# A change to a kernel

A Trainium2 kernel in raw Bass. Each change is traced through the code before it is run; then its result is given, and at the end why.

## The inputs

The reference program's inputs, by name, type and shape:

~~~text
x: float32 [16, 56, 128]
ctx_1024: float32 [16, 1500, 128]
fside_SxS2_0: float32 [56, 1500]
L0_attn_Wq: float32 [128, 128]
L0_attn_Wk: float32 [128, 128]
L0_attn_Wv: float32 [128, 128]
L0_attn_Wo: float32 [128, 128]
L0_xattn_W_q: float32 [128, 1024]
L0_xattn_W_k: float32 [128, 1024]
L0_xattn_W_v: float32 [128, 1024]
L0_xattn_W_out: float32 [1024, 128]
L0_xattn_b_out: float32 [128]
L0_ffn_gate_w: float32 [128, 8]
L0_ffn_w1: float32 [8, 128, 512]
L0_ffn_w2: float32 [8, 512, 128]
L1_attn_wq_c: float32 [128]
L1_attn_wq_b: float32 [128]
L1_attn_wk_c: float32 [128]
L1_attn_wk_b: float32 [128]
L1_attn_wv_c: float32 [128]
L1_attn_wv_b: float32 [128]
L1_attn_wo_c: float32 [128]
L1_attn_wo_b: float32 [128]
L1_xattn_W_q: float32 [128, 128]
L1_xattn_b_q: float32 [128]
L1_xattn_W_k: float32 [128, 128]
L1_xattn_b_k: float32 [128]
L1_xattn_W_v: float32 [128, 128]
L1_xattn_b_v: float32 [128]
L1_xattn_W_o: float32 [128, 128]
L1_xattn_b_o: float32 [128]
L1_ffn_Wg: float32 [128, 8]
L1_ffn_bg: float32 [8]
L1_ffn_Wt: float32 [128, 1]
L1_ffn_bt: float32 [1]
L1_ffn_W1: float32 [8, 128, 512]
L1_ffn_b1: float32 [8, 512]
L1_ffn_W2: float32 [8, 512, 128]
L1_ffn_b2: float32 [8, 128]
~~~

## The kernel

This version passes the check below. Parts that the changes do not touch are left out, as marked.

~~~python
import math
import numpy as np
import concourse.bass as bass
from concourse import mybir
from contextlib import ExitStack
B, S, D = 16, 56, 128
NTOK = B * S
HALF = NTOK // 2
QTOK = NTOK // 4
HB = B // 2
NH = 16
HQ = NH * S
NT = HQ // 128
HD = D // NH
XD = 64
S2 = 1500
KC = 125
NC = S2 // KC
KB = 500
NKB = S2 // KB
E = 8
FF = 512
NF = FF // 128
CAP = 2 * S // E
EPS = 1e-5
THRESHOLD = 0.125
TROWS = (128, 2 * S)
GROUPS = ((4, 3), (4, 4))
# ... lines 29 to 37 stand in the diff
    ctx = ExitStack()
    with ctx:
        def sb(name, shape, dt=fp32):
            return ctx.enter_context(nc.sbuf_tensor(name, shape, dt))
        def sem(name):
            return ctx.enter_context(nc.semaphore(name))
        ident = sb("ident", [128, 128])
        ones = sb("ones", [128, 128])
        mean_w = sb("mean_w", [128, 128])
        eps = sb("eps", [128, 1])
        head_mask = sb("head_mask", [128, NH])
        batch_mask = sb("batch_mask", [128, B])
# ... lines 50 to 59 stand in the diff
        xa_bv = sb("xa_bv", [128, D])
        gate_w = [sb(f"gate_w{l}", [128, WCOLS]) for l in range(2)]
        gate_b = sb("gate_b", [S, WCOLS])
        b1 = sb("b1", [128, 2, E * NF])
# ... lines 64 to 79 stand in the diff
        def halved(rows, cols):
            at = hl_taken[0]
            hl_taken[0] += cols
            assert hl_taken[0] <= HL_COLS, hl_taken
            return HL[0:rows, at:at + cols]
        kH, kL, qH, qL = ([halved(128, n) for i in range(2)] for n in (S2, S2, HQ, HQ))
        vH, vL = (halved(128, NC * 128).rearrange("p (c d) -> p c d", c=NC) for i in range(2))
        pH, pL = ([halved(128, 512) for i in range(3)] for i in range(2))
        bias_rows = halved(128, S2)
# ... lines 89 to 95 stand in the diff
        q_quad_diag = [halved(3 * QUAD, HQ) for i in range(2)]
        hl_taken = [0]
        xn_hl = [halved(128, NTOK) for i in range(2)]
# ... lines 99 to 109 left out
        taken = [0]
        def carve(rows, cols):
            at = taken[0]
            taken[0] += cols
            assert taken[0] <= B * HQ
            return QO_flat[0:rows, at:at + cols]
# ... lines 116 to 122 left out
        taken = [NTOK]
# ... lines 124 to 134 left out
        taken = [0]
# ... lines 136 to 140 left out
        gate_stat = carve(S, 4 * B).rearrange("p (k b) -> p k b", k=4)
        gT = carve(128, S)
        work, work2 = carve(128, 64), carve(128, 64)
# ... lines 144 to 154 stand in the diff
        def two(bank):
            return PS[:, bank:bank + 2, 0:HALF]
        def half_of(x, h):
# ... lines 158 to 165 stand in the diff
        ln_mean, ln_centred, ln_squared, ln_var, ln_std, ln_inv, ln_spread, xn_ready = (
            sem(n) for n in ("ln_mean", "ln_centred", "ln_squared", "ln_var", "ln_std", "ln_inv", "ln_spread",
                             "xn_ready"))
        dve_step = sem("dve_step")
        pool_step = sem("pool_step")
# ... lines 171 to 182 stand in the diff
        ld_w = [[sem(f"ld_w{l}{i}") for i in range(2)] for l in range(2)]
        class Chain:
            def __init__(self):
                self.count = 0
            def link(self, eng, ins):
# ... lines 188 to 194 stand in the diff
            else:
                pe.wait_ge(x_ready, n)
# ... lines 197 to 202 stand in the diff
                    mm = nc.tensor.matmul(PS[32 * j:32 * j + 32, 2, 0:QTOK], mean_w[:, 0:32],
                                          SQ[:, j * QTOK:(j + 1) * QTOK], start=True, stop=True)
# ... lines 205 to 229 left out
        def wait_past(eng, signal, b, back):
            if not isinstance(b, int) or b >= back:
                eng.wait_ge(signal, b - (back - 1))
        def live(b):
            return not isinstance(b, int) or 0 <= b < B
        def rounds(eng, step):
# ... lines 236 to 240 left out
            for i in range(B - 2, B + 2):
                step(i, i % 2)
        def self_tensor(pe, l, n):
# ... lines 244 to 259 stand in the diff
                wait_past(pe, m["sub"], b, 2)
                pe.wait_ge(m["diag"], b + 1)
                for j in range(NT):
                    mm = nc.tensor.matmul(PS[:, p, j * S:(j + 1) * S], q_diag[p][:, j * 128:(j + 1) * 128],
                                          k_all[:, bass.ds(b * S, S)], start=True, stop=True)
                mm.then_inc(m["scores"], 1)
# ... lines 266 to 276 left out
            def values(b, p):
                for j in range(4):
                    r = slice(32 * j, 32 * j + 32)
                    mm = nc.tensor.matmul(PS[r, 6 + p, 0:4 * S], v_now[p][:, r],
                                          sm_pT[p][:, j * 4 * S:(j + 1) * 4 * S], start=True, stop=True)
                mm.then_inc(m["pv"], 1)
# ... lines 283 to 301 left out
        def self_gpsimd(pool, l):
            m = sa[l]
            def diagonal(b, p):
                wait_past(pool, m["scores"], b, 2)
                q = q_all[:, bass.ds(b * S, S)].rearrange("p (a q) -> p a q", a=1)
                nc.gpsimd.tensor_tensor(
                    q_diag[p][:, :].rearrange("p (h q) -> p h q", h=NH), q.broadcast_to([128, NH, S]),
                    head_mask[:, :].rearrange("p (h a) -> p h a", a=1).broadcast_to([128, NH, S]),
                    ALU.mult).then_inc(m["diag"], 1)
# ... lines 311 to 321 stand in the diff
                for k in range(2):
                    diagonal(i + k, k)
        def self_scalar(act, l):
            m = sa[l]
            def exps(b, p):
                act.wait_ge(m["sub"], b + 1)
                wait_past(act, m["norm"], b, 2)
                nc.scalar.activation(sm_d[p][:, :, :], sm_d[p][:, :, :], ACT.Exp).then_inc(m["exp"], 1)
# ... lines 330 to 400 left out
            def normalise(b, p):
                dve.wait_ge(m["exp"], b + 1)
                chain.link(dve, nc.vector.tensor_reduce(stat(p, 1), sm_d[p][:, :, :], AX, ALU.add))
                chain.link(dve, nc.vector.reciprocal(stat(p, 2), stat(p, 1)))
                wait_past(dve, m["tr"], b, 2)
                nc.vector.tensor_tensor(sm_p[p].rearrange("p (j s) -> p j s", j=8)[:, 0:NT, 0:S],
                                        sm_d[p][:, :, :], spread(stat(p, 2)), ALU.mult)\
                    .then_inc(m["norm"], 1)
# ... lines 409 to 424 left out
        def fold_tensor(pe):
            pe.wait_ge(ld_fold, 16 * 4)
            for k in range(8):
# ... lines 428 to 434 left out
                mm.then_inc(fold_mm, 1)
# ... lines 436 to 445 stand in the diff
            nc.vector.tensor_copy(bias_sel, s)
            chain.link(dve, nc.vector.tensor_copy(bias_rows, f))
            nc.vector.tensor_tensor(bias_rows[64:128, :], f[64:128, :], bias_rows[64:128, :].bitcast(fp32),
                                    ALU.subtract).then_inc(bias_split, 1)
# ... lines 450 to 459 left out
        def cross_tensor(pe, l, n):
            m = xa[l]
            tiles = sum(GROUPS[l])
            def project(b, par, piece):
# ... lines 464 to 496 left out
                wait_past(pe, m["exp"], NKB * (tiles * b + s) + j, NKB)
# ... lines 498 to 510 left out
                    pe.wait_ge(m["exp"], NKB * (tiles * b + (GA if g == 0 else tiles)))
# ... lines 512 to 644 left out
            product(B - 1, 1, 1, NC - 2)
            product(B - 1, 1, 1, NC - 1)
# ... lines 647 to 652 stand in the diff
                for h in range(parts):
                    if l == 0:
# ... lines 655 to 659 left out
            mm.then_inc(m["out"], 1)
# ... lines 661 to 674 stand in the diff
                if len(x.shape) == 3:
                    o = o.rearrange("p (a b) -> p a b", a=1)
                return o.broadcast_to(list(x.shape))
            def link(ins):
                ins.then_inc(pool_step, 1)
                pool_count[0] = pool_count[0] + 1
                steps[0] += 1
                pool.wait_ge(pool_step, pool_count[0])
            def halve(hi, lo, x, last):
                link(nc.gpsimd.tensor_tensor(hi, x, once(x), ALU.mult))
                nc.gpsimd.tensor_tensor(lo, x, hi.bitcast(fp32), ALU.subtract).then_inc(last, 1)
            def queries(b, par):
                wait_past(pool, m["scores"], NKB * tiles * b, NKB * tiles + 1)
                if l == 0:
                    nc.gpsimd.tensor_copy(qH[par], QO_flat[:, bass.ds(b * HQ, HQ)]).then_inc(m["qh"], 1)
                else:
# ... lines 691 to 696 left out
                    dst = q_quad_diag[par].rearrange("p (g j c) -> p g j c", g=2, j=4)
                    for g in range(2):
                        ins = nc.gpsimd.tensor_tensor(dst[:, g, :, :], by_tile[:, g, :, :],
                                                      once(by_tile[:, g, :, :]), ALU.mult)
                    link(ins)
                    for g in range(2):
                        low = slice(QUAD, 2 * QUAD)
                        ins = nc.gpsimd.tensor_tensor(dst[low, g, :, :], by_tile[low, g, :, :],
                                                      dst[low, g, :, :].bitcast(fp32), ALU.subtract)
                    ins.then_inc(m["q"], 1)
                    pool.wait_ge(m["q"], b + 1)
            def keys(b, par):
# ... lines 709 to 726 stand in the diff
                    wait_past(pool, m["pv"], 2 * NC * b + 4 * i, 9)
                    c = slice(4 * i, 4 * i + 4)
# ... lines 729 to 757 left out
            def load(b):
                if l == 0:
                    wait_past(sp, m["kspl"], b, 1)
                else:
                    wait_past(sp, m["vmm"], 3 * b, 1)
                sp.dma_start(ctxT[:, :], t["ctx_T"][bass.ds(b, 1), :, :].rearrange("a p n -> (a p) n"))\
                    .then_inc(ld_k[l], 16)
                if l == 0:
                    wait_past(sp, m["vspl"], 3 * b, 1)
                    sp.dma_start(ctxV[0:KC, :, :],
                                 t["ctx_1024"][bass.ds(b, 1), :, :].rearrange("a (c p) d -> (a p) c d", p=KC))\
                        .then_inc(ld_v, 16)
# ... lines 770 to 776 left out
        def cross_scalar(act, l):
            m = xa[l]
            tiles = sum(GROUPS[l])
            if l == 0:
                for h in range(0, NH, 2):
                    act.wait_ge(m["qp"], h + 1)
                    for a in range(2):
                        ins = nc.scalar.activation(
# ... lines 785 to 796 stand in the diff
                at = 2 * NC * b + NC * g + k
                n = TROWS[l] * GROUPS[l][g]
                act.wait_ge(m["tr"], at + 1)
                wait_past(act, m["pv"], at, 3)
# ... lines 801 to 806 left out
            def exps(b, s, j):
                g = 0 if s < GA else 1
                if j == 0:
                    act.wait_ge(m["mx"], tiles * b + s + 1)
# ... lines 811 to 868 left out
        def cross_vector(dve, l, chain):
# ... lines 870 to 887 left out
            def values(b, par, piece):
                dve.wait_ge(m["vmm"], 3 * b + piece + 1)
                if piece == 0:
                    wait_past(dve, m["pv"], 2 * NC * b, 2 * NC + 1)
                nc.vector.tensor_tensor(
                    vals[par][0:KC, 4 * piece:4 * piece + 4, :],
                    PS[0:KC, 7, :].rearrange("p (c d) -> p c d", c=4),
                    xa_bv[0:KC, :].rearrange("p (a d) -> p a d", a=1).broadcast_to([KC, 4, D]),
                    ALU.add).then_inc(m["vev"], 1)
# ... lines 897 to 899 left out
                    dve.wait_ge(m["scores"], NKB * (tiles * b + s) + j + 1)
# ... lines 901 to 905 left out
                wait_past(dve, m["exp"], NKB * (tiles * b + s) + NKB - 1, NKB * tiles)
# ... lines 907 to 920 left out
                    nc.vector.tensor_copy(pT[k % 3][0:KC, 0:n], PS[0:KC, 3 + k % 2, 0:n]).then_inc(m["trc"], 1)
# ... lines 922 to 924 left out
                dve.wait_ge(m["exp"], NKB * (tiles * b + GA * g + size))
# ... lines 926 to 940 left out
                nc.vector.tensor_tensor(dst, PS[:, 5 + g, 0:n], inv_cols[:, 0:n], ALU.mult).then_inc(m["norm"], 1)
# ... lines 942 to 947 left out
            def queries(b, par, part):
                dve.wait_ge(m["qh"], b + 1)
                n = HQ // 2
                c = slice(part * n, part * n + n)
                nc.vector.tensor_tensor(qL[par][:, c], QO_flat[:, bass.ds(b * HQ + part * n, n)],
                                        qH[par][:, c].bitcast(fp32), ALU.subtract).then_inc(m["q"], 1)
# ... lines 954 to 988 left out
            dve.wait_ge(m["out"], 1)
# ... lines 990 to 995 stand in the diff
            pe.wait_ge(xn_ready, 2 * n + 2)
            if l == 0:
                pe.wait_ge(ld_ffn, 16 * FFN_LOADS)
# ... lines 999 to 1067 left out
            def halve(hl, x, signal):
                nc.gpsimd.tensor_tensor(hl[0], x, ones[:, 0:1].broadcast_to([128, FF]), ALU.mult)\
                    .then_inc(pool_step, 1)
                pool_count[0] = pool_count[0] + 1
                pool.wait_ge(pool_step, pool_count[0])
                nc.gpsimd.tensor_tensor(hl[1], x, hl[0].bitcast(fp32), ALU.subtract).then_inc(signal, 1)
# ... lines 1074 to 1087 left out
        def experts_sync(sp, l):
            m = ff[l]
            def load(e, par):
                wait_past(sp, m["w2sp"], e, 2)
                w1s = t["L0_ffn_w1" if l == 0 else "L1_ffn_W1"]
                w2s = t["L0_ffn_w2" if l == 0 else "L1_ffn_W2"]
                sp.dma_start(w1[par], w1s[bass.ds(e, 1), :, :].rearrange("a c f -> (a c) f"))\
                    .then_inc(ld_w[l][par], 16)
                sp.dma_start(w2[par], w2s[bass.ds(e, 1), :, :].rearrange("a (g p) d -> (a p) g d", p=128))\
                    .then_inc(ld_w[l][par], 16)
            if l == 0:
# ... lines 1099 to 1105 stand in the diff
            with sp.Fori(2, E - 1, 2) as i:
                load(i, 0)
                load(i + 1, 1)
        def experts_scalar(act, l):
# ... lines 1110 to 1112 left out
            ins = nc.scalar.activation(gate[:, :, 0:E], gate[:, :, 0:E], ACT.Exp)
            if l == 1:
                ins = nc.scalar.activation(gate[:, :, E:WCOLS], gate[:, :, E:WCOLS], ACT.Exp, scale=-1.0)
            ins.then_inc(m["gexp"], 1)
            nc.scalar.preload_act_table(func)
            def gelu(e, f):
                act.wait_ge(m["h"], NF * e + f + 1)
                wait_past(act, m["hlo"], NF * e + f, NF)
                bias = b1[:, l, bass.ds(e * NF + f, 1)]
# ... lines 1122 to 1154 left out
        def experts_vector(dve, l, chain):
# ... lines 1156 to 1233 left out
            def step(e, par, final=False):
# ... lines 1235 to 1241 left out
                ins = nc.vector.tensor_tensor(halves(XC[:, :]), two(4), halves(w_cols[:, par, :]), ALU.mult)
# ... lines 1243 to 1246 left out
                ins = nc.vector.tensor_tensor(X[:, :], X[:, :], XC[:, :], ALU.add)
# ... lines 1248 to 1261 left out
        @block.sync
# ... lines 1263 to 1271 stand in the diff
            sp.dma_start(sa_bv[:, :], t["sa_bv"].broadcast_to([128, D])).then_inc(ld_sa, 16)
            for w, name in enumerate(("xa0_qT", "xa0_kT", "xa0_vT", "L0_xattn_W_out")):
                sp.dma_start(fold_in[w], t[name].rearrange("(g p) c -> p g c", p=128))\
                    .then_inc(ld_fold, 16)
# ... lines 1276 to 1285 left out
            for b in range(B):
                sp.dma_start(b2[b * E:(b + 1) * E, :], t["L1_ffn_b2"]).then_inc(ld_ffn, 16)
            for w, name in enumerate(("xa1_q", "xa1_k", "xa1_v", "xa1_o")):
                sp.dma_start(xa_w[:, w, :], t[name]).then_inc(ld_xa, 16)
            sp.dma_start(xa_bq[:, :], t["xa_bq"]).then_inc(ld_xa, 16)
            for w, name in ((1, "L1_xattn_b_k"), (3, "L1_xattn_b_o"),
# ... lines 1292 to 1300 stand in the diff
            sp.wait_ge(out_done, 16)
        @block.gpsimd
        def _(pool):
            pool.wait_ge(ld_const, 16 * CONST_LOADS)
            self_gpsimd(pool, 0)
# ... lines 1306 to 1312 stand in the diff
            act.dma_start(ident[:, :], t["ident"]).then_inc(ld_const, 16)
            act.dma_start(head_mask[:, :], t["head_mask"]).then_inc(ld_const, 16)
            act.dma_start(rope[:, :, :], t["rope"]).then_inc(ld_const, 16)
            act.dma_start(quad_mask[:, :], t["quad_mask"]).then_inc(ld_const, 16)
            act.dma_start(batch_mask[:, :], t["batch_mask"]).then_inc(ld_const, 16)
# ... lines 1318 to 1326 left out
            act.wait_ge(ld_ffn, 16 * FFN_LOADS)
            experts_scalar(act, 0)
            norm_scalar(act, 3)
# ... lines 1330 to 1336 stand in the diff
        def _(pe):
            pe.wait_ge(ld_const, 16 * CONST_LOADS)
# ... lines 1339 to 1342 left out
            cross_tensor(pe, 0, 1)
            norm_tensor(pe, 2)
# ... lines 1345 to 1352 stand in the diff
        def _(dve):
# ... lines 1354 to 1365 left out
            dve.wait_ge(ld_xa, 16 * XA_LOADS)
            cross_vector(dve, 0, chain)
            norm_vector(dve, 2)
            dve.wait_ge(ld_ffn, 16 * FFN_LOADS)
            experts_vector(dve, 0, chain)
# ... lines 1371 to 1377 stand in the diff
    import concourse.bacc as bacc
# ... lines 1379 to 1428 left out
~~~

## The check

Each version is built for the chip and then run in the instruction-level simulator with its race detector on. The run must end, and the outputs must be finite and agree with the reference within bounds. A version can fail by a data race, a semaphore race, a deadlock, NaN or inf, wrong values, a read of memory that it has not written, or a refusal by the build. The simulator fills memory that was never written with NaN and refuses most reads of bytes that still belong to an earlier tile.

## Change 1, to the kernel above

~~~diff
--- before.py
+++ after.py
@@ -29,9 +29,11 @@
 GA = 4
 QUAD = 4 * HD
 WCOLS = E + 1
-HL_COLS = 4 * S2 + 4 * HQ + 2 * NC * 128 + 6 * 512 + S2 + HQ
+HL_COLS = 12 * S2 + 3 * HQ
+KROWS = 3 * QUAD + 2
+SCOLS = 256
 CONST_LOADS = 6
-SA_LOADS, XA_LOADS, FFN_LOADS = 12, 9, 6 + B
+SA_LOADS, XA_LOADS, FFN_LOADS = 8, 9, 6 + B
 def decoder_kernel(nc, t, out):
     fp32, fp32r = mybir.dt.float32, mybir.dt.float32r
     ALU, ACT, AX = mybir.AluOpType, mybir.ActivationFunctionType, mybir.AxisListType.X
@@ -50,10 +52,9 @@
         expert_mask = sb("expert_mask", [128, E])
         rope = sb("rope", [128, 2, S])
         quad_mask = sb("quad_mask", [128, 4])
-        sa_w = [sb(f"sa_w{l}", [128, 4, 128]) for l in range(2)]
+        sa_w = sb("sa_w", [128, 4, 128])
         sa_bias = sb("sa_bias", [128, 4])
         sa_bv = sb("sa_bv", [128, D])
-        vo_fold = sb("vo_fold", [128, NH, 128])
         xa_bq = sb("xa_bq", [3 * QUAD, 4])
         xa_w = sb("xa_w", [128, 4, 128])
         xa_bias = sb("xa_bias", [128, 5])
@@ -64,16 +65,18 @@
         b2 = sb("b2", [128, D])
         X = sb("X", [128, NTOK])
         QO = sb("QO", [128, B, HQ])
-        ctxT = sb("ctxT", [128, S2])
-        ctxV = sb("ctxV", [128, NC, 128])
+        ctx_area = sb("ctx_area", [128, S2 + NC * 128])
+        ctxT = ctx_area[:, 0:S2]
+        ctxV = ctx_area[:, S2:S2 + NC * 128].rearrange("p (c d) -> p c d", c=NC)
         prob = [sb("prob_a", [128, 4, S2]), sb("prob_b", [128, 3, S2])]
         part_max = sb("part_max", [128, 2, NKB])
         neg_max = sb("neg_max", [128, 2 * GA])
         part_sum = sb("part_sum", [128, 2 * GA, NKB])
         row_sum = sb("row_sum", [128, 2 * GA])
         row_inv = sb("row_inv", [128, 2 * GA])
-        inv_diag = [sb(f"inv_diag{i}", [128, 4, 128]) for i in range(2)]
-        inv_cols = sb("inv_cols", [128, 512])
+        inv_area = sb("inv_area", [128, 3 * 512])
+        inv_diag = [inv_area[:, i * 512:(i + 1) * 512].rearrange("p (a c) -> p a c", a=4) for i in range(2)]
+        inv_cols = inv_area[:, 1024:1536]
         pause = sb("pause", [128, 1])
         HL = sb("HL", [128, HL_COLS], fp32r)
         hl_taken = [0]
@@ -89,7 +92,6 @@
         bias_sel = halved(128, HQ)
         w1 = [ctxT[:, i * FF:(i + 1) * FF] for i in range(2)]
         w2 = [ctxV[:, i * NF:(i + 1) * NF, :] for i in range(2)]
-        k_now = vo_fold[:, :, :].rearrange("p h c -> p (h c)")[:, 4 * 128:4 * 128 + S2]
         hl_taken = [0]
         kH_flat, kL_flat = halved(128, S2), halved(128, S2)
         k_quad = [[halved(3 * QUAD, S2) for j in range(4)] for i in range(2)]
@@ -144,11 +146,33 @@
         top8 = carve(128, 16).rearrange("p (r t) -> p r t", r=2)
         w_be = carve(128, S)
         prob0, prob1 = (prob[g][:, :, :].rearrange("p j n -> p (j n)") for g in range(2))
+        hl_taken = [0]
+        late_k = [halved(KROWS, 4 * S2) for i in range(3)]
+        taken = [0]
+        late_out = carve(128, B * 4 * S)
+        late_qHL = carve(3 * QUAD, 4 * NTOK).bitcast(fp32r).rearrange("p (j t) -> p j t", j=4)
+        late_q = [halved(KROWS, HQ) for i in range(3)]
+        late_v = [carve(128, NC * 128).rearrange("p (c d) -> p c d", c=NC) for i in range(2)]
+        late_v.append(prob1[:, 0:NC * 128].rearrange("p (c d) -> p c d", c=NC))
+        late_wq = carve(128, 4 * 3 * QUAD).rearrange("p (j r c) -> p j r c", j=4, r=3)
+        late_nm = [carve(2 * S, 8) for i in range(2)]
+        late_nmHL = [carve(2 * S, 16).bitcast(fp32r) for i in range(2)]
+        late_nmT = [carve(16, 2 * S).bitcast(fp32r) for i in range(2)]
+        late_inv = carve(128, 4 * S)
+        late_p = [prob0[0:KC, i * HQ:(i + 1) * HQ] for i in range(4)]
+        late_acc = [carve(KC, HQ) for i in range(2)]
+        late_kH = prob1[:, 3 * NTOK:3 * NTOK + S2].bitcast(fp32r)
+        late_kL = ctx_area[:, 0:S2].bitcast(fp32r)
+        late_wo = carve(128, 4 * 128).rearrange("p (h o) -> p h o", h=4)
+        late_ctx = [prob0[:, 4 * HQ:4 * HQ + S2], inv_area[:, 0:S2]]
         XC, SQ, XN = (prob1[:, i * NTOK:(i + 1) * NTOK] for i in range(3))
         ln_scale = SQ[:, 0:QTOK]
         qk_fold = prob0[:, S2 + HQ:S2 + HQ + NH * 128].rearrange("p (h c) -> p h c", h=NH)
         free = (ctxT[:, 0:1024], ctxV[:, :, :].rearrange("p c d -> p (c d)")[:, 0:1024],
                 prob1[:, 3 * NTOK:3 * NTOK + 1024], prob0[:, S2 + HQ + NH * 128:S2 + HQ + NH * 128 + 1024])
+        vo_kept = nc.dram_tensor("vo_kept", (128, NH * 128), fp32).ap()
+        vo_first = [x.rearrange("p (h c) -> p h c", h=NH // 2) for x in free[0:2]]
+        vo_fold = prob0[:, 0:NH * 128].rearrange("p (h c) -> p h c", h=NH)
         fold_in = [x.rearrange("p (g c) -> p g c", g=8) for x in free]
         PS = ctx.enter_context(nc.psum_tensor("PS", [128, 8, 512], fp32))
         PSF = PS[:, :, :].rearrange("p a b -> p (a b)")
@@ -158,8 +182,8 @@
             return x[:, h * HALF:(h + 1) * HALF]
         def halves(x):
             return x.rearrange("p (a b) -> p a b", a=2)
-        ld_x, ld_const, ld_sa, ld_fold, ld_xa, ld_ffn, ld_bias = (
-            sem(n) for n in ("ld_x", "ld_const", "ld_sa", "ld_fold", "ld_xa", "ld_ffn", "ld_bias"))
+        ld_x, ld_const, ld_sa, ld_sa1, ld_fold, ld_xa, ld_ffn, ld_bias = (
+            sem(n) for n in ("ld_x", "ld_const", "ld_sa", "ld_sa1", "ld_fold", "ld_xa", "ld_ffn", "ld_bias"))
         out_done = sem("out_done")
         consts_set = sem("consts_set")
         x_ready = sem("x_ready")
@@ -171,12 +195,14 @@
         pool_count = [0]
         names = ("q v qkv diag wo scores sub exp norm tr vnow trc pv att out").split()
         sa = [{n: sem(f"sa{l}_{n}") for n in names} for l in range(2)]
-        fold_mm, fold_ev = sem("fold_mm"), sem("fold_ev")
+        fold_mm, fold_ev, vo_out = sem("fold_mm"), sem("fold_ev"), sem("vo_out")
         bias_split = sem("bias_split")
-        names = ("q scores mx exp tr trc pv idiag inv invc norm out "
-                 "qh trh tra stack kspl vspl kmm kev vmm vev vo wo qp qpa qpd").split()
-        xa = [{n: sem(f"xa{l}_{n}") for n in names} for l in range(2)]
+        names = "q scores mx exp tr trc pv idiag inv invc norm out qh trh kspl vspl qp qpa qpd".split()
+        xa = [{n: sem(f"xa0_{n}") for n in names}]
         ld_k = [sem(f"ld_k{l}") for l in range(2)]
+        names = ("wqrep qp qhi qlo qset ones kmm khi klo stack vmm vev mxmm mx nmsplit nmtr nmcopy nmrow "
+                 "sc exp pv padd sum norm wo out").split()
+        la = {n: sem(f"late_{n}") for n in names}
         ld_v = sem("ld_v")
         names = ("logit gexp gsub gates gtr blk xsp bsp w1sp w2sp wsel wmm wcols h hact hhi hlo y ymul b2mm").split()
         ff = [{n: sem(f"ff{l}_{n}") for n in names} for l in range(2)]
@@ -188,7 +214,7 @@
                 ins.then_inc(dve_step, 1)
                 self.count = self.count + 1
                 eng.wait_ge(dve_step, self.count)
-        def norm_tensor(pe, n):
+        def norm_tensor(pe, n, between=None):
             if n == 0:
                 pe.wait_ge(ld_x, 16)
                 pe.wait_ge(consts_set, 1)
@@ -197,6 +223,8 @@
             for h in range(2):
                 nc.tensor.matmul(PS[:, h, 0:HALF], mean_w[:, :], half_of(X, h), start=True, stop=True)\
                     .then_inc(ln_mean, 1)
+            if between:
+                between()
             for h in range(2):
                 pe.wait_ge(ln_squared, 2 * n + h + 1)
                 for j in range(2 * h, 2 * h + 2):
@@ -244,16 +272,18 @@
             m = sa[l]
             if l == 0:
                 pe.wait_ge(ld_sa, 16 * SA_LOADS)
+            else:
+                pe.wait_ge(ld_sa1, 16 * 4)
             for h in range(2):
                 pe.wait_ge(xn_ready, 2 * n + h + 1)
                 for w in range(2):
-                    mm = nc.tensor.matmul(PS[:, 2 * h + w, 0:HALF], sa_w[l][:, w, :], half_of(XN, h),
+                    mm = nc.tensor.matmul(PS[:, 2 * h + w, 0:HALF], sa_w[:, w, :], half_of(XN, h),
                                           start=True, stop=True)
                     if h == 1:
                         mm.then_inc(m["q"], 1)
             for b in range(B):
                 mm = nc.tensor.matmul(PS[0:S, 4 + b // 4, (b % 4) * 128:(b % 4 + 1) * 128],
-                                      XN[:, b * S:(b + 1) * S], sa_w[l][:, 2, :], start=True, stop=True)
+                                      XN[:, b * S:(b + 1) * S], sa_w[:, 2, :], start=True, stop=True)
             mm.then_inc(m["v"], 1)
             pe.wait_ge(m["qkv"], 3)
             def scores(b, p):
@@ -311,11 +341,14 @@
             pool.wait_ge(m["qkv"], 1)
             diagonal(0, 0)
             diagonal(1, 1)
-            pool.wait_ge(ld_sa, 16 * SA_LOADS)
+            if l == 0:
+                pool.wait_ge(ld_sa, 16 * SA_LOADS)
+            else:
+                pool.wait_ge(ld_sa1, 16 * 4)
             pool.wait_ge(m["qkv"], 3)
             nc.gpsimd.tensor_tensor(
                 wo_quad,
-                sa_w[l][:, 3, :].rearrange("p (a o) -> p a o", a=1).broadcast_to([128, 4, 128]),
+                sa_w[:, 3, :].rearrange("p (a o) -> p a o", a=1).broadcast_to([128, 4, 128]),
                 quad_mask[:, :].rearrange("p (h a) -> p h a", a=1).broadcast_to([128, 4, 128]),
                 ALU.mult).then_inc(m["wo"], 1)
             with pool.Fori(2, B - 1, 2) as i:
@@ -436,10 +469,21 @@
         def fold_scalar(act):
             for k in range(8):
                 act.wait_ge(fold_mm, k + 1)
-                dst = (qk_fold, vo_fold)[k // 4][:, :, :].rearrange("p (g a) c -> p a g c", a=2)
-                nc.scalar.activation(dst[:, k // 2 % 2, 4 * (k % 2):4 * (k % 2) + 4, :],
+                if k < 4:
+                    dst = qk_fold.rearrange("p (g a) c -> p a g c", a=2)[:, k // 2 % 2, 4 * (k % 2):4 * (k % 2) + 4, :]
+                else:
+                    dst = vo_first[k % 2].rearrange("p (g a) c -> p a g c", a=2)[:, k // 2 % 2, :, :]
+                nc.scalar.activation(dst,
                                      PS[:, 4 + k % 4, :].rearrange("p (h c) -> p h c", h=4), ACT.Copy,
                                      scale=XD ** -0.5 if k < 4 else 1.0).then_inc(fold_ev, 1)
+        def keep_fold(sp):
+            sp.wait_ge(fold_ev, 8)
+            for i in range(2):
+                sp.dma_start(vo_kept[:, i * 1024:(i + 1) * 1024], free[i]).then_inc(vo_out, 16)
+            sp.wait_ge(vo_out, 32)
+        def take_fold(sp):
+            sp.wait_ge(xa[0]["tr"], 2 * NC * (B - 1) + NC)
+            sp.dma_start(prob0[:, 0:NH * 128], vo_kept).then_inc(vo_out, 16)
         def bias_vector(dve, chain):
             f, s = prob0[:, 0:S2], prob0[:, S2:S2 + HQ]
             dve.wait_ge(ld_bias, 48)
@@ -647,6 +691,7 @@
             sums(B - 1, 1)
             if l == 1:
                 pe.wait_ge(m["wo"], 1)
+            pe.wait_ge(vo_out, 48)
             parts = NH if l == 0 else 4
             for a in range(2):
                 pe.wait_ge(m["norm"], 2 * HB * (a + 1))
@@ -661,14 +706,6 @@
         def cross_gpsimd(pool, l):
             m = xa[l]
             tiles = sum(GROUPS[l])
-            if l == 1:
-                pool.wait_ge(x_ready, 2)
-                pool.wait_ge(ld_xa, 16 * XA_LOADS)
-                nc.gpsimd.tensor_tensor(
-                    vo_fold[:, 0:4, :],
-                    xa_w[:, 3, :].rearrange("p (a o) -> p a o", a=1).broadcast_to([128, 4, 128]),
-                    quad_mask[:, :].rearrange("p (h a) -> p h a", a=1).broadcast_to([128, 4, 128]),
-                    ALU.mult).then_inc(m["wo"], 1)
             steps = [0]
             def once(x):
                 o = ones[0:x.shape[0], 0:1]
@@ -709,18 +746,6 @@
                 if l == 0:
                     pool.wait_ge(ld_k[0], (b + 1) * 16)
                     halve(kH[par], kL[par], ctxT[:, :], m["kspl"])
-                else:
-                    wait_past(pool, m["stack"], 12 * 16 * b, 1)
-                    for piece in range(NKB):
-                        pool.wait_ge(m["kev"], NKB * b + piece + 1)
-                        c = slice(piece * KB, (piece + 1) * KB)
-                        halve(kH_flat[:, c], kL_flat[:, c], k_now[:, c], m["kspl"])
-                    pool.wait_ge(m["kspl"], NKB * b + NKB)
-                    nc.gpsimd.tensor_tensor(pause[:, :], ones[:, 0:1], ones[:, 0:1], ALU.mult)
-                    for j in range(4):
-                        for r, half in enumerate((kH_flat, kH_flat, kL_flat)):
-                            nc.gpsimd.dma_start(k_quad[par][j][r * QUAD:(r + 1) * QUAD, :],
-                                                half[j * QUAD:(j + 1) * QUAD, :]).then_inc(m["stack"], 16)
             def context(b):
                 pool.wait_ge(ld_v, (b + 1) * 16)
                 for i in range(3):
@@ -785,12 +810,6 @@
                             QO[:, a * HB:(a + 1) * HB, h * S:(h + 1) * S],
                             PS[:, a, 0:HALF].rearrange("p (b s) -> p b s", b=HB), ACT.Copy)
                     ins.then_inc(m["qpa"], 1)
-            def keys(b, piece):
-                act.wait_ge(m["kmm"], NKB * b + piece + 1)
-                if piece == 0:
-                    wait_past(act, m["kspl"], NKB * b, 1)
-                nc.scalar.activation(k_now[:, piece * KB:(piece + 1) * KB], PS[:, 7, 0:KB], ACT.Identity,
-                                     bias=xa_bias[:, 1:2]).then_inc(m["kev"], 1)
             def copy_chunk(b, g, k):
                 if l == 1 and not by_scalar(g, k):
                     return
@@ -990,6 +1009,330 @@
             bias = xa_bias[:, 4:5] if l == 0 else xa_bias[:, 3:4]
             nc.vector.scalar_tensor_tensor(halves(X[:, :]), two(0), bias, halves(X[:, :]), ALU.add, ALU.add)\
                 .then_inc(x_ready, 1)
+        def late_scores(half):
+            step = SCOLS + half * (SCOLS - 4 * S)
+            at = (3 + half) * 512
+            return PSF[0:KC, at:at + 2 * step].rearrange("p (a q) -> p a q", a=2)[:, :, 0:4 * S]
+        def late_tensor(pe):
+            m = la
+            def keys(b, piece, bank):
+                if piece == 0:
+                    pe.wait_ge(ld_k[1], 16 * (b + 1))
+                nc.tensor.matmul(PS[:, bank, 0:KB], xa_w[:, 1, :], late_ctx[b % 2][:, piece * KB:(piece + 1) * KB],
+                                 start=True, stop=True).then_inc(m["kmm"], 1)
+            def values(b, piece, bank):
+                for j in range(4):
+                    c = 4 * piece + j
+                    mm = nc.tensor.matmul(PS[0:KC, bank, j * 128:(j + 1) * 128],
+                                          late_ctx[b % 2][:, c * KC:(c + 1) * KC], xa_w[:, 2, :],
+                                          start=True, stop=True)
+                mm.then_inc(m["vmm"], 1)
+            def project(b, piece):
+                if piece == 0:
+                    pe.wait_ge(m["vev"], 3 * b)
+                    pe.wait_ge(m["nmcopy"], b - 1)
+                elif piece < 4:
+                    pe.wait_ge(m["khi"], 3 * b + piece)
+                    pe.wait_ge(m["klo"], 3 * b + piece)
+                else:
+                    pe.wait_ge(m["vev"], 3 * b + piece - 3)
+                if piece < 3:
+                    keys(b, piece, 7)
+                else:
+                    values(b, piece - 3, 7)
+            def maxima(b, s):
+                if s == 0:
+                    pe.wait_ge(m["stack"], 16 * 12 * (b + 1))
+                    pe.wait_ge(m["qset"], b + 1)
+                if b or s:
+                    pe.wait_ge(m["mx"], 8 * b + s)
+                for w in range(NKB):
+                    mm = nc.tensor.matmul(PS[0:2 * S, w, 0:KB], late_q[b % 3][0:3 * QUAD, s * 2 * S:(s + 1) * 2 * S],
+                                          late_k[b % 3][0:3 * QUAD, (s // 2) * S2 + w * KB:(s // 2) * S2 + (w + 1) * KB],
+                                          start=True, stop=True)
+                mm.then_inc(m["mxmm"], 1)
+            def turn_maxima(b):
+                pe.wait_ge(m["nmsplit"], b + 1)
+                pe.wait_ge(m["vev"], 3 * min(b + 2, B))
+                nc.tensor.transpose(PS[0:16, 7, 0:2 * S], late_nmHL[b % 2].bitcast(fp32),
+                                    ident[0:2 * S, 0:2 * S]).then_inc(m["nmtr"], 1)
+            def scores(b, c, half):
+                at = 2 * (NC * b + c) + half
+                if c == 0 and half == 0:
+                    pe.wait_ge(m["nmrow"], 2 * 16 * (b + 1))
+                if at >= 2:
+                    pe.wait_ge(m["exp"], at - 1)
+                for a in range(2):
+                    j = 2 * half + a
+                    first = min(j * 4 * S, HQ - SCOLS)
+                    mm = nc.tensor.matmul(PS[0:KC, 3 + half, a * SCOLS:(a + 1) * SCOLS],
+                                          late_k[b % 3][:, j * S2 + c * KC:j * S2 + (c + 1) * KC],
+                                          late_q[b % 3][:, first:first + SCOLS], start=True, stop=True)
+                mm.then_inc(m["sc"], 1)
+            def product(b, c):
+                if c == 0:
+                    if b >= 2:
+                        pe.wait_ge(m["norm"], b - 1)
+                    pe.wait_ge(m["vev"], 3 * b + 3)
+                pe.wait_ge(m["exp"], 2 * (NC * b + c) + 2)
+                for j in range(4):
+                    r = slice(32 * j, 32 * j + 32)
+                    mm = nc.tensor.matmul(PS[r, 5 + b % 2, 0:4 * S], late_v[b % 3][0:KC, c, r],
+                                          late_p[c % 4][:, j * 4 * S:(j + 1) * 4 * S], start=c == 0, stop=c == NC - 1)
+                mm.then_inc(m["pv"], 1)
+            def sums(b):
+                pe.wait_ge(m["padd"], (NC - 1) * (b + 1))
+                for j in range(4):
+                    mm = nc.tensor.matmul(PS[32 * j:32 * j + 32, 5 + b % 2, 4 * S:8 * S], ones[0:KC, 0:32],
+                                          late_acc[b % 2][:, j * 4 * S:(j + 1) * 4 * S], start=True, stop=True)
+                mm.then_inc(m["sum"], 1)
+            def out_half(a):
+                pe.wait_ge(m["norm"], HB * (a + 1))
+                for h in range(4):
+                    x = late_out.rearrange("p (b q) -> p b q", b=B)[:, a * HB:(a + 1) * HB, h * S:(h + 1) * S]
+                    mm = nc.tensor.matmul(PS[:, a, 0:HALF], late_wo[:, h, :], x, start=h == 0, stop=h == 3)
+                mm.then_inc(m["out"], 1)
+            def first_projection():
+                for piece in range(3):
+                    keys(0, piece, 4 + piece)
+                values(0, 0, 7)
+            def rest():
+                pe.wait_ge(xn_ready, 2 * 4 + 2)
+                pe.wait_ge(m["wqrep"], 1)
+                for j in range(4):
+                    if j >= 2:
+                        pe.wait_ge(m["qlo"], j - 1)
+                        pe.wait_ge(m["qhi"], j - 1)
+                    for a in range(2):
+                        mm = nc.tensor.matmul(PS[0:3 * QUAD, 2 * (j % 2) + a, 0:HALF],
+                                              late_wq[:, j, :, :].rearrange("p r c -> p (r c)"),
+                                              XN[:, a * HALF:(a + 1) * HALF], start=True, stop=True)
+                    mm.then_inc(m["qp"], 1)
+                for piece in range(4, 6):
+                    project(0, piece)
+                pe.wait_ge(m["qlo"], 4)
+                pe.wait_ge(m["qhi"], 4)
+                pe.wait_ge(m["vev"], 3)
+                for s in range(8):
+                    if s < 6:
+                        if s == 0:
+                            keys(1, 0, 7)
+                        else:
+                            project(1, s)
+                    maxima(0, s)
+                turn_maxima(0)
+                for b in range(B):
+                    for c in range(NC):
+                        scores(b, c, 0)
+                        scores(b, c, 1)
+                        if c < 8 and b + 1 < B:
+                            maxima(b + 1, c)
+                        if b + 2 < B and (c < 3 or 7 <= c < 10):
+                            project(b + 2, c if c < 3 else c - 4)
+                        if c == 10 and b + 1 < B:
+                            turn_maxima(b + 1)
+                        if c:
+                            product(b, c - 1)
+                        elif b:
+                            product(b - 1, NC - 1)
+                        if c == 2 and b:
+                            sums(b - 1)
+                product(B - 1, NC - 1)
+                sums(B - 1)
+                pe.wait_ge(m["wo"], 1)
+                out_half(0)
+                out_half(1)
+            return first_projection, rest
+        def late_gpsimd(pool):
+            m = la
+            def queries(b):
+                if b >= 3:
+                    pool.wait_ge(m["sc"], 2 * NC * (b - 2))
+                q = late_qHL.bitcast(fp32)[:, :, b * S:(b + 1) * S].rearrange("p j (a q) -> p j a q", a=1)
+                nc.gpsimd.tensor_tensor(
+                    late_q[b % 3][0:3 * QUAD, 0:HQ].rearrange("p (j r q) -> p j r q", j=4, r=4),
+                    q.broadcast_to([3 * QUAD, 4, 4, S]),
+                    quad_mask[0:3 * QUAD, :].rearrange("p (j r a) -> p j r a", j=1, a=1)
+                    .broadcast_to([3 * QUAD, 4, 4, S]), ALU.mult).then_inc(m["qset"], 1)
+            def add(b, c):
+                pool.wait_ge(m["exp"], 2 * (NC * b + c) + 2)
+                if c == 1:
+                    if b >= 2:
+                        pool.wait_ge(m["sum"], b - 1)
+                    before = late_p[0]
+                else:
+                    pool.wait_ge(m["padd"], (NC - 1) * b + c - 1)
+                    before = late_acc[b % 2]
+                nc.gpsimd.tensor_tensor(late_acc[b % 2], before, late_p[c % 4], ALU.add).then_inc(m["padd"], 1)
+            pool.wait_ge(sa[1]["diag"], B)
+            for i in range(3):
+                ins = nc.gpsimd.memset(late_k[i][3 * QUAD:KROWS, :].bitcast(fp32), 1.0)
+            ins.then_inc(m["ones"], 1)
+            pool.wait_ge(m["ones"], 1)
+            pool.wait_ge(ld_xa, 16 * XA_LOADS)
+            pool.wait_ge(x_ready, 4)
+            nc.gpsimd.tensor_tensor(
+                late_wo,
+                xa_w[:, 3, :].rearrange("p (a o) -> p a o", a=1).broadcast_to([128, 4, 128]),
+                quad_mask[:, :].rearrange("p (h a) -> p h a", a=1).broadcast_to([128, 4, 128]),
+                ALU.mult).then_inc(m["wo"], 1)
+            pool.wait_ge(m["wo"], 1)
+            pool.wait_ge(m["qlo"], 4)
+            pool.wait_ge(m["qhi"], 4)
+            queries(0)
+            queries(1)
+            for b in range(B):
+                for c in range(1, NC):
+                    add(b, c)
+                    if c == 2 and b + 2 < B:
+                        queries(b + 2)
+        def late_sync(sp):
+            m = la
+            def load(b):
+                if b >= 2:
+                    sp.wait_ge(m["vmm"], 3 * (b - 1))
+                sp.dma_start(late_ctx[b % 2], t["ctx_T"][b:b + 1, :, :].rearrange("a p n -> (a p) n"))\
+                    .then_inc(ld_k[1], 16)
+            def stack(b):
+                sp.wait_ge(m["khi"], 3 * (b + 1))
+                sp.wait_ge(m["klo"], 3 * (b + 1))
+                if b >= 3:
+                    sp.wait_ge(m["sc"], 2 * NC * (b - 2))
+                for j in range(4):
+                    for r, half in enumerate((late_kH, late_kH, late_kL)):
+                        sp.dma_start(late_k[b % 3][r * QUAD:(r + 1) * QUAD, j * S2:(j + 1) * S2].bitcast(fp32),
+                                     half[j * QUAD:(j + 1) * QUAD, :].bitcast(fp32)).then_inc(m["stack"], 16)
+            sp.wait_ge(x_ready, 3)
+            load(0)
+            load(1)
+            for b in range(B):
+                stack(b)
+                if b + 2 < B:
+                    load(b + 2)
+        def late_scalar(act):
+            m = la
+            def keys(b, piece, bank):
+                act.wait_ge(m["kmm"], 3 * b + piece + 1)
+                if b and piece == 0:
+                    act.wait_ge(m["stack"], 16 * 12 * b)
+                nc.scalar.activation(late_kH[:, piece * KB:(piece + 1) * KB], PS[:, bank, 0:KB], ACT.Identity,
+                                     bias=xa_bias[:, 1:2]).then_inc(m["khi"], 1)
+            def exps(b, c, half):
+                at = 2 * (NC * b + c) + half
+                act.wait_ge(m["sc"], at + 1)
+                n = NC * b + c - 4
+                if n >= 0 and half == 0:
+                    act.wait_ge(m["pv"], n + 1)
+                    act.wait_ge(m["padd"], (NC - 1) * (n // NC) + max(n % NC, 1))
+                nc.scalar.activation(
+                    late_p[c % 4][:, half * 8 * S:(half + 1) * 8 * S].rearrange("p (a q) -> p a q", a=2),
+                    late_scores(half), ACT.Exp,
+                    scale=HD ** -0.5).then_inc(m["exp"], 1)
+            def place_maxima(b):
+                act.wait_ge(m["nmtr"], b + 1)
+                if b >= 2:
+                    act.wait_ge(m["nmrow"], 2 * 16 * (b - 1))
+                nc.scalar.activation(late_nmT[b % 2], PS[0:16, 7, 0:2 * S], ACT.Copy).then_inc(m["nmcopy"], 1)
+                act.wait_ge(m["nmcopy"], b + 1)
+                act.wait_ge(m["ones"], 1)
+                if b >= 3:
+                    act.wait_ge(m["sc"], 2 * NC * (b - 2))
+                for r in range(2):
+                    act.dma_start(
+                        late_q[b % 3].bitcast(fp32)[3 * QUAD + r:3 * QUAD + r + 1, 0:HQ],
+                        late_nmT[b % 2].bitcast(fp32)[8 * r:8 * r + 8, :]).then_inc(m["nmrow"], 16)
+            for piece in range(3):
+                keys(0, piece, 4 + piece)
+            for j in range(4):
+                act.wait_ge(m["qp"], j + 1)
+                nc.scalar.activation(late_qHL[:, j, :].rearrange("p (a t) -> p a t", a=2),
+                                     PS[0:3 * QUAD, 2 * (j % 2):2 * (j % 2) + 2, 0:HALF], ACT.Identity,
+                                     bias=xa_bq[:, j:j + 1]).then_inc(m["qhi"], 1)
+            for piece in range(3):
+                keys(1, piece, 7)
+            place_maxima(0)
+            for b in range(B):
+                for c in range(NC):
+                    exps(b, c, 0)
+                    exps(b, c, 1)
+                    if b + 2 < B and c < 3:
+                        keys(b + 2, c, 7)
+                    if c == 10 and b + 1 < B:
+                        place_maxima(b + 1)
+            nc.scalar.preload_act_table(ACT.Sqrt)
+        def late_vector(dve, chain):
+            m = la
+            def keys(b, piece, bank):
+                dve.wait_ge(m["khi"], 3 * b + piece + 1)
+                if b and piece == 0:
+                    dve.wait_ge(m["stack"], 16 * 12 * b)
+                c = slice(piece * KB, (piece + 1) * KB)
+                nc.vector.scalar_tensor_tensor(late_kL[:, c], PS[:, bank, 0:KB], xa_bias[:, 1:2],
+                                               late_kH[:, c].bitcast(fp32), ALU.add, ALU.subtract)\
+                    .then_inc(m["klo"], 1)
+            def values(b, piece):
+                dve.wait_ge(m["vmm"], 3 * b + piece + 1)
+                if b >= 3 and piece == 0:
+                    dve.wait_ge(m["pv"], NC * (b - 2))
+                nc.vector.tensor_tensor(
+                    late_v[b % 3][0:KC, 4 * piece:4 * piece + 4, :],
+                    PS[0:KC, 7, :].rearrange("p (c d) -> p c d", c=4),
+                    xa_bv[0:KC, :].rearrange("p (a d) -> p a d", a=1).broadcast_to([KC, 4, D]),
+                    ALU.add).then_inc(m["vev"], 1)
+            def maxima(b, s):
+                dve.wait_ge(m["mxmm"], 8 * b + s + 1)
+                nc.vector.tensor_reduce(late_nm[b % 2][:, s:s + 1], PS[0:2 * S, 0:NKB, 0:KB],
+                                        mybir.AxisListType.XY, ALU.max, negate=True).then_inc(m["mx"], 1)
+            def split_maxima(b):
+                dve.wait_ge(m["mx"], 8 * (b + 1))
+                if b >= 2:
+                    dve.wait_ge(m["nmtr"], b - 1)
+                hl = late_nmHL[b % 2]
+                chain.link(dve, nc.vector.tensor_copy(hl[:, 0:8], late_nm[b % 2]))
+                nc.vector.tensor_tensor(hl[:, 8:16], late_nm[b % 2], hl[:, 0:8].bitcast(fp32), ALU.subtract)\
+                    .then_inc(m["nmsplit"], 1)
+            def normalise(b):
+                dve.wait_ge(m["sum"], b + 1)
+                dve.wait_ge(m["pv"], NC * (b + 1))
+                chain.link(dve, nc.vector.reciprocal(late_inv, PS[:, 5 + b % 2, 4 * S:8 * S]))
+                nc.vector.tensor_tensor(late_out[:, b * 4 * S:(b + 1) * 4 * S], PS[:, 5 + b % 2, 0:4 * S], late_inv,
+                                        ALU.mult).then_inc(m["norm"], 1)
+            nc.vector.tensor_copy(late_wq, xa_w[:, 0, :].rearrange("p (j a c) -> p j a c", j=4, a=1)
+                                  .broadcast_to([128, 4, 3, QUAD])).then_inc(m["wqrep"], 1)
+            for piece in range(3):
+                keys(0, piece, 4 + piece)
+            values(0, 0)
+            for j in range(4):
+                dve.wait_ge(m["qhi"], j + 1)
+                low = slice(QUAD, 2 * QUAD)
+                at = late_qHL[low, j, :].rearrange("p (a t) -> p a t", a=2)
+                nc.vector.scalar_tensor_tensor(at, PS[low, 2 * (j % 2):2 * (j % 2) + 2, 0:HALF], xa_bq[low, j:j + 1],
+                                               at.bitcast(fp32), ALU.add, ALU.subtract).then_inc(m["qlo"], 1)
+            values(0, 1)
+            values(0, 2)
+            for s in range(8):
+                if s < 3:
+                    keys(1, s, 7)
+                elif s < 6:
+                    values(1, s - 3)
+                maxima(0, s)
+            split_maxima(0)
+            for b in range(B):
+                for c in range(NC):
+                    if b + 2 < B and c < 3:
+                        keys(b + 2, c, 7)
+                    if c < 8 and b + 1 < B:
+                        maxima(b + 1, c)
+                    if c == 8 and b + 1 < B:
+                        split_maxima(b + 1)
+                    if b + 2 < B and 7 <= c < 10:
+                        values(b + 2, c - 7)
+                    if c == 3 and b:
+                        normalise(b - 1)
+            normalise(B - 1)
+            dve.wait_ge(m["out"], 2)
+            nc.vector.scalar_tensor_tensor(halves(X[:, :]), two(0), xa_bias[:, 3:4], halves(X[:, :]), ALU.add, ALU.add)\
+                .then_inc(x_ready, 1)
         def experts_tensor(pe, l, n):
             m = ff[l]
             ng = E if l == 0 else WCOLS
@@ -1099,7 +1442,7 @@
                 sp.wait_ge(xa[0]["kspl"], B)
                 sp.wait_ge(xa[0]["vspl"], 3 * B)
             else:
-                sp.wait_ge(xa[1]["vmm"], 3 * B)
+                sp.wait_ge(la["vmm"], 3 * B)
                 sp.wait_ge(x_ready, 5)
             load(0, 0)
             load(1, 1)
@@ -1263,9 +1606,7 @@
         def _(sp):
             sp.dma_start(X[:, :], t["x_T"]).then_inc(ld_x, 16)
             for w, name in enumerate(("sa0_q", "sa0_k", "sa0_v", "sa0_o")):
-                sp.dma_start(sa_w[0][:, w, :], t[name]).then_inc(ld_sa, 16)
-            for w, name in enumerate(("sa1_q", "sa1_k", "sa1_v", "sa1_o")):
-                sp.dma_start(sa_w[1][:, w, :], t[name]).then_inc(ld_sa, 16)
+                sp.dma_start(sa_w[:, w, :], t[name]).then_inc(ld_sa, 16)
             for w, name in enumerate(("L1_attn_wq_b", "L1_attn_wk_b")):
                 sp.dma_start(sa_bias[:, w:w + 1], t[name]).then_inc(ld_sa, 16)
             sp.dma_start(sa_bias[:, 3:4], t["L1_attn_wo_b"]).then_inc(ld_sa, 16)
@@ -1292,9 +1633,14 @@
                             (4, "L0_xattn_b_out")):
                 sp.dma_start(xa_bias[:, w:w + 1], t[name]).then_inc(ld_xa, 16)
             sp.dma_start(xa_bv[:, :], t["xa_bv"].broadcast_to([128, D])).then_inc(ld_xa, 16)
+            keep_fold(sp)
+            sp.wait_ge(x_ready, 1)
+            for w, name in enumerate(("sa1_q", "sa1_k", "sa1_v", "sa1_o")):
+                sp.dma_start(sa_w[:, w, :], t[name]).then_inc(ld_sa1, 16)
             cross_sync(sp, 0)
+            take_fold(sp)
             experts_sync(sp, 0)
-            cross_sync(sp, 1)
+            late_sync(sp)
             experts_sync(sp, 1)
             sp.wait_ge(x_ready, 6)
             sp.dma_start(out, X[:, :]).then_inc(out_done, 16)
@@ -1306,7 +1652,7 @@
             cross_gpsimd(pool, 0)
             experts_gpsimd(pool, 0)
             self_gpsimd(pool, 1)
-            cross_gpsimd(pool, 1)
+            late_gpsimd(pool)
             experts_gpsimd(pool, 1)
         @block.scalar
         def _(act):
@@ -1330,7 +1676,7 @@
             self_scalar(act, 1)
             norm_scalar(act, 4)
             act.wait_ge(ld_xa, 16 * XA_LOADS)
-            cross_scalar(act, 1)
+            late_scalar(act)
             norm_scalar(act, 5)
             experts_scalar(act, 1)
         @block.tensor
@@ -1345,8 +1691,9 @@
             experts_tensor(pe, 0, 2)
             norm_tensor(pe, 3)
             self_tensor(pe, 1, 3)
-            norm_tensor(pe, 4)
-            cross_tensor(pe, 1, 4)
+            first_projection, late_rest = late_tensor(pe)
+            norm_tensor(pe, 4, first_projection)
+            late_rest()
             norm_tensor(pe, 5)
             experts_tensor(pe, 1, 5)
         @block.vector
@@ -1371,7 +1718,7 @@
             norm_vector(dve, 3)
             self_vector(dve, 1, chain)
             norm_vector(dve, 4)
-            cross_vector(dve, 1, chain)
+            late_vector(dve, chain)
             norm_vector(dve, 5)
             experts_vector(dve, 1, chain)
 def kernel(**inputs):
~~~

### Trace

1. The hunks in order.
- HL grows to `12 * S2 + 3 * HQ`; `KROWS`=98, `SCOLS`=256, SA_LOADS 12 to 8.
- One `sa_w` serves both layers; the SBUF `vo_fold` goes.
- `ctx_area` holds ctxT and ctxV; `inv_area` holds inv_diag and inv_cols; `k_now` goes.
- `late_*` views are laid over HL, QO, prob0, prob1, ctx_area and inv_area; `vo_kept` is DRAM.
- New semaphores are ld_sa1, vo_out and `la`; `xa` keeps one layer and fewer names.
- `norm_tensor` gains `between`.
- Self attention layer 1 waits ld_sa1.
- The fold evicts into `vo_first`; `keep_fold` and `take_fold` go through DRAM; the layer 0 out product waits vo_out 48.
- Layer 1 key code leaves cross_gpsimd and cross_scalar.
- Five `late_*` functions replace layer 1 cross attention, and the engine queues call them.

2. Space. HL goes from 18124 to 20688 columns, +10256 bytes; one sa_w (2048) and vo_fold (8192) go, so the net is +16. The printed allocations: HL 82752, prob 42000, QO 57344, ctx 12144, inv 6144, X 3584, about 5632 for ident/ones/mean_w/sa_w/xa_w, b1 256, b2 512, the two bv 1024, small ones about 1008: about 212400 bytes. The Trainium skill's SBUF page leaves about 208 KiB, 212992. It fits narrowly. Carves: late_k 18000 + late_q 2688 = 20688, exactly HL_COLS. QO: 3584+3584+3072+384+16+32+224+224+1792+512 = 13424, below 14336.

3. Does the folded V/O weight survive? `k >= 4` writes free[0] and free[1] after fold_mm 5 or more. The printed pairing puts heads 8*(k%2) onward in `vo_first[k % 2]`, matching `vo_kept` columns i*1024. `sp.wait_ge(vo_out, 32)` covers both stores before ctxT is reloaded. `take_fold` waits tr 24*15+12, all g=0 transposes of the last batch, before prob0 is overwritten; PE waits 48. The fold's matmul operands lie in omitted lines.

4. Is sa_w overwritten too soon? SP waits `x_ready` 1, after layer 0's output, which used wo_quad and all projections. The pool and PE wait ld_sa1 64, the total of four loads. SA_LOADS 8 = 4+2+1+1. This closes.

5. PSUM at the start. `first_projection` uses banks 4 to 7 while norm uses 0 to 3; layer 1's self attention finished by x_ready 4. Bank 7 afterwards: project(0,4) waits vev 1, project(0,5) vev 2, keys(1,0) vev 3; project(1,1) waits khi 4 and klo 4. ACT reads first, DVE waits khi. For b=0, c=0: project(2,0) waits vev 6 and nmcopy 1, after turn_maxima(0). turn_maxima(1) at c=10 waits vev 9. For turn_maxima(15), `min(17,16)` gives 48, and the preceding nmcopy is implied by scores(14,0) having waited nmrow 480. No conflict there.

6. Other banks. maxima(b,s) waits mx 8b+s over banks 0 to 2. scores(at) waits exp at-1, so bank 3+half has been read. The windows: j=3 starts at min(672,640)=640, so its valid part is at 256+32=288; `late_scores(1)` has step 288 and ends at 288+224=512, within bank 4. sums(b) starts in bank 5+b%2 only after product(b,11), so clearing bits harms no open group; product(b,0) waits norm b-1. The last batch: sums(15) waits padd 176. Good.

7. Rotation of SBUF. late_p: exps at n waits pv n+1 and padd; for n=0 that is padd 1, which read both late_p[0] and late_p[1]. late_v[b%3] waits pv 12*(b-2); late_k and late_q wait sc 24*(b-2). late_v[2] lies over XC/SQ but values(2) follows the norm. late_kL is ctx_area, whose experts data was finished by x_ready 3. late_k's memset of partitions 96 and 97 waits only sa1 diag 16; whether self attention keeps anything else in HL is in omitted lines.

8. Operand rules. `late_qHL` low rows start at 32 for output, PSUM input and bias alike. The fp32r DMAs on SP and ACT are bitcast to fp32 on both sides, so nothing casts. Row 96 takes `[1, 896]` from `[8, 112]`: equal element counts, s-major as late_q columns are. Whether the builder accepts the unequal shapes is not shown.

9. Deadlock? keys(1,0) on ACT waits stack 192, which SP issues after khi 3, klo 3. stack(3) waits sc 24 and is needed in loop 2. load(2) waits vmm 3, already issued before maxima(0,0). exps(0,4) waits pv 1, issued at c=1. No cycle is found.

10. Now the counts on DMA semaphores. stack: `act.wait_ge(m["stack"], 16 * 12 * b)` precedes khi of batch b, so stack(b) starts only when all earlier increments have landed. nmrow: turn_maxima(b+1) follows scores(b), which waited 32(b+1). Each of these has one group in flight.

11. ld_k[1] is different. `late_sync` runs `load(0)` then `load(1)` with nothing between, as the wait applies only `if b >= 2`. Both do `.then_inc(ld_k[1], 16)`. PE's keys(0,0) does `pe.wait_ge(ld_k[1], 16 * (b + 1))`, that is 16. Can load(1)'s increments help meet 16? Each DMA raises the count from up to 16 engines finishing independently; the skill's DMA page says completion is not FIFO per issuing engine and warns of exactly two DMAs in flight on one semaphore, asking for one per slot. With 15 of load(0) and one of load(1), the wait passes while late_ctx[0] has stale partitions.

12. Does another wait close it? Before the first keys PE has waited only x_ready 4, unrelated to the loads. Step 11 repeats: load(2) waits vmm 3, which does not imply load(1) landed, and keys(1) waits 32; load(b+2) may likewise be in flight beside load(b+1). In the other loads, such as ld_w, each parity has its own semaphore and the two loads of a slot are waited as a total; ld_k[0] keeps one load in flight through kspl. Nothing orders the two increments here.

13. Weighing. Space, banks, rotation and waits otherwise hold. The ambiguous wait on ld_k[1] exists on every schedule, because load(0) and load(1) are issued back to back; it would be met at the first keys matmul of layer 1. A data race on late_ctx[0] is the same fault's consequence. A builder objection to the row DMA, or a detector that treats one queue's DMAs as ordered, would change the outcome. The forecast is a semaphore race.

Verdict before the run: it fails with a semaphore race (chance of passing: 30 in 100).

### Result

The version failed with a semaphore race.

~~~text
SemaphoreRace: PE (I-7830) waits for semaphore $175 ld_k1 >= 16, which can be met by SP (I-163) (incremented it to 16) and also by SP (I-164) (incremented it to 32): on hardware the wait may pass after either.
~~~

## Trying a fix

Steps 11 and 12 found this. PE's `ld_k1 >= 16` is the wait in `keys(0, 0)`; I-163 and I-164 are `load(0)` and `load(1)`, raising one semaphore to 16 and 32. Each slot of `late_ctx` needs its own semaphore and count.

~~~diff
--- before.py
+++ after.py
@@ -200,5 +200,5 @@
         names = "q scores mx exp tr trc pv idiag inv invc norm out qh trh kspl vspl qp qpa qpd".split()
         xa = [{n: sem(f"xa0_{n}") for n in names}]
-        ld_k = [sem(f"ld_k{l}") for l in range(2)]
+        ld_k = [sem(f"ld_k{l}") for l in range(3)]
         names = ("wqrep qp qhi qlo qset ones kmm khi klo stack vmm vev mxmm mx nmsplit nmtr nmcopy nmrow "
                  "sc exp pv padd sum norm wo out").split()
@@ -1018,5 +1018,5 @@
             def keys(b, piece, bank):
                 if piece == 0:
-                    pe.wait_ge(ld_k[1], 16 * (b + 1))
+                    pe.wait_ge(ld_k[1 + b % 2], 16 * (b // 2 + 1))
                 nc.tensor.matmul(PS[:, bank, 0:KB], xa_w[:, 1, :], late_ctx[b % 2][:, piece * KB:(piece + 1) * KB],
                                  start=True, stop=True).then_inc(m["kmm"], 1)
@@ -1193,5 +1193,5 @@
                     sp.wait_ge(m["vmm"], 3 * (b - 1))
                 sp.dma_start(late_ctx[b % 2], t["ctx_T"][b:b + 1, :, :].rearrange("a p n -> (a p) n"))\
-                    .then_inc(ld_k[1], 16)
+                    .then_inc(ld_k[1 + b % 2], 16)
             def stack(b):
                 sp.wait_ge(m["khi"], 3 * (b + 1))
~~~

`load(b + 2)` waits for `vmm` 3 * (b + 1), which follows PE's wait for `load(b)`, so each slot's semaphore has one load in flight and its count is 16 * (b // 2 + 1). One semaphore is added, still fewer than in the passing kernel. The remaining risk is a fault hidden by this early stop: the row DMA of the maxima, an overlap of `late_*` views in left-out code, or values out of bounds. Chance of passing: 70 in 100.

The patched version failed with a data race.

~~~text
RaceCondition: Single-core race (core 0)
WRITE(QO) without proper synchronization with prior op READ(QO) which is DVE instruction #1585, but this WRITE is only synchronized with DVE instructions through #1584.
Prior Instruction I-14077 : DVE TensorTensor wait:S[dve_step]>=556 out=[dt.float32@QO_set+3136:[[14336, 128], [1, 224]]] in=[dt.float32@PS_set+2560:[[4096, 128], [1, 224]], dt.float32@QO_set+10896:[[14336, 128], [1, 224]]] op=AluOpType.mult  update:S[late_norm]++1
Current Instruction I-14080 : DVE Reciprocal wait:S[late_pv]>=192 out=[dt.float32@QO_set+10896:[[14336, 128], [1, 224]]] in=[dt.float32@PS_set+3296:[[4096, 128], [1, 224]]]  update:S[dve_step]++1
~~~

### A second try, on top of the first

The first fault is gone; another that it hid now shows. I-14077 is the multiply of `normalise(14)`: output offset 3136 = 14 * 224. It reads `late_inv`, which the reciprocal of `normalise(15)`, I-14080, overwrites. The reciprocal is ordered only through DVE #1584; the multiply is #1585. Its waits, `sum` 16 and `late_pv` 192, follow `product(15, 0)`, where PE waited for `norm` 14 and not 15. In earlier rounds the `chain.link` of `split_maxima` stands between two calls of `normalise`; in round 15 the guard `b + 1 < B` drops it. The change's single `late_inv` and this missing wait set it off. The reciprocal has to wait for the previous multiply, `norm` b. Of the other printed late buffers that DVE rewrites, none shows the slip.

~~~diff
--- before.py
+++ after.py
@@ -1293,4 +1293,6 @@
                     .then_inc(m["nmsplit"], 1)
             def normalise(b):
+                if b:
+                    dve.wait_ge(m["norm"], b)
                 dve.wait_ge(m["sum"], b + 1)
                 dve.wait_ge(m["pv"], NC * (b + 1))
~~~

Each call of `normalise` raises `norm` once, so before call b the count reaches b from multiplies already issued on DVE: the wait can always be met and orders the read of `late_inv` before its rewrite. No space or semaphore is added. The race sat in the last batch, so what remains is the output product, the final norm and the experts over reused areas, plus the values themselves. The final norm and the experts follow `out` and `x_ready` 5, which weighs for a pass. Chance of passing: 76 in 100.

The patched version passed the check.

The run confirms both patches together; the patched version was not run on a chip. Two semaphores separate the loads in flight, and the `norm` wait orders each multiply's read of `late_inv` before the next reciprocal. That cures both faults. In the calls before the last one `split_maxima` already supplied that order, so the wait adds an order only in the last call. The split of `ld_k` alone does not pass: the first patched version stopped at the data race.

## Why change 1 failed

The first fault rests on a rule in the Trainium skill's DMA page: when two DMAs in flight share a semaphore, a wait for the count of one does not say which one landed, so each in-flight slot needs its own. In the first kernel both layers refilled one `ctxT`. Layer 1's loads waited `wait_past(sp, m["vmm"], 3 * b, 1)`, so one load was in flight at a time.

The second fault rests on the rule that the race check applies inside one engine too: on DVE a buffer may be rewritten only after a wait or an explicit drain that covers its last read. Order in DVE's queue is not counted as such a wait. The new `late_inv` has one copy, and its rewrite was covered only by waits that served other work and ended one batch early.

A chip can be harmed by the first fault: the skill page reports stale partitions seen on trn2 with this sharing. This kernel was not run there, and no run shown tells whether a chip would be harmed by the second fault.

The trace in hindsight. Step 11 decided the first result, and it holds. Step 12 holds too: it closed the search for another ordering and showed the later recurrence.

Step 13 went too far with "Space, banks, rotation and waits otherwise hold". Step 7 listed some of the rotated buffers and left out `late_inv`, which has one copy for all batches; the first try's run stopped there.

The doubts about the space sum (212400 against 212992 bytes) and the `[1, 896]` from `[8, 112]` row DMA are settled for the checker: the failing version got past the build, and the patched version keeps that DMA and passed. Steps 3 and 7 left points to omitted lines. Step 4 also rests partly on them, since the layer 0 output code is not printed in full.

To carry over. When a change lets a second load start before the first has been waited for, check whether both increment one semaphore and whether a wait for the first count can be met by the second. If it can, wait for the total of the loads in flight, or give each buffer in flight its own semaphore and check that its next load is issued only after the previous wait on it has passed. For every copy of a buffer that is rewritten, a single copy above all, look for the wait, direct or through other work, between its last read and its next write in the final round too, where guards drop work that supplied the order.
